# A change to a kernel

A Trainium2 kernel in raw Bass. Each change is traced through the code before it is run; then its result is given, and at the end why.

## The inputs

The reference program's inputs, by name, type and shape:

~~~text
L0_attn_x: float32 [2, 1024, 128]
L0_attn_Wq: float32 [128, 128]
L0_attn_Wk: float32 [128, 128]
L0_attn_Wv: float32 [128, 128]
L0_attn_Wo: float32 [128, 128]
L0_attn_lq1: float32 [4]
L0_attn_lk1: float32 [4]
L0_attn_lq2: float32 [4]
L0_attn_lk2: float32 [4]
L0_attn_rms_w: float32 [8]
L0_ffn_W_r: float32 [128, 128]
L0_ffn_W_k: float32 [128, 128]
L0_ffn_W_v: float32 [128, 128]
L0_ffn_mu_r: float32 [128]
L0_ffn_mu_k: float32 [128]
~~~

## The kernel

This version passes the check below. Parts that the changes do not touch are left out, as marked.

~~~python
import math
from contextlib import ExitStack
import concourse.bass as bass
from concourse import mybir
F32 = mybir.dt.float32
BF16 = mybir.dt.bfloat16
ALU = mybir.AluOpType
ACT = mybir.ActivationFunctionType
AX = mybir.AxisListType
P = 128
BANK = 512
HEADS = 16
D = P // HEADS // 2
VW = 2 * D
SUBS = 4
PAIR = 2
HALF = 256
STRIP = 32
VPAD = STRIP // 2
LAMBDA_INIT = 0.8 - 0.6 * math.exp(-0.3 * 12)
RMS_EPS = 1e-5
LN_EPS = 1e-5
NEG = -1e30
TERMS = [(0, 1), (0, 2), (0, 0), (1, 0), (2, 0), (1, 1)]
FILL = len(TERMS) * D
COARSE = FILL + 2
ROWS = COARSE + 3
MAX_UNITS = [
    ([(P * i, i, i, 1) for i in range(4)], True, (4, 0, 4)),
    ([(P * i, 4 + i, 4 + i, 1) for i in range(4)], True, (4, 16, 4)),
    ([(0, 4, 0, 4)], False, (1, 17, 1)),
    ([(0, 5, 0, 4)], False, (1, 21, 1)),
    ([(0, 6, 0, 4)], False, (1, 25, 1)),
    ([(0, 7, 0, 4)], False, (1, 29, 1)),
    ([(0, 2, 0, 2), (256, 6, 4, 2)], False, (2, 9, 17)),
    ([(0, 3, 0, 2), (256, 7, 4, 2)], False, (2, 13, 17)),
    ([(0, 1, 0, 1), (128, 3, 2, 1), (256, 5, 4, 1), (384, 7, 6, 1)], False, (4, 7, 8)),
]
NU = len(MAX_UNITS)
MSLOTS = 4
QUADS = [
    [(0, 0, 0, 512)],
    [(0, 1, 0, 384), (0, 3, 384, 128)],
    [(0, 2, 0, 256), (1, 6, 256, 256)],
    [(1, 0, 0, 512)],
    [(1, 1, 0, 512)],
    [(1, 2, 0, 512)],
    [(1, 3, 0, 512)],
    [(1, 4, 0, 512)],
    [(1, 5, 0, 384), (1, 7, 384, 128)],
]
NQ = len(QUADS)
FIRST_HALF = 3
DIAG = [[col for c, kb, col, w in parts if kb // 4 == c] for parts in QUADS]
NSEL = sum(map(len, DIAG))
SEL_BY = [sum(map(len, DIAG[: k + 1])) for k in range(NQ)]
BLOCKS_OF = [(0, 3), (1, 2)]
def sum_pieces(k):
    pieces = []
    for c, kb, col, w in QUADS[k]:
        first = 4 - w // P
        for ab, own in enumerate(BLOCKS_OF):
            blocks = [q for q in own if q >= first]
            if blocks:
                cols = [col + P * (q - first) for q in blocks]
                pieces.append((c, kb, ab, 2 - len(blocks), cols))
    return pieces
EARLY = 6
assert EARLY < NU
TAKE_AT, TURN_AT, MAXIMA_AT = 3, 5, 6
LAG = 4
HALF_AT = LAG + FIRST_HALF
NORM_STEPS = 13
EX_BANKS = 3
def ex_slot(b, i):
    return 2 * b + i + 2 * (b > TURN_AT) + (b > MAXIMA_AT)
SUMS_SLOT = ex_slot(TURN_AT, 1) + 1
MAXIMA_SLOT = ex_slot(MAXIMA_AT, 1) + 1
RING = ex_slot(NQ - 1, 1) + 1
assert RING % EX_BANKS == 0
TILE_AT = {ex_slot(b, i): 2 * b + i for b in range(NQ) for i in range(2)}
def wait(eng, sem, value):
    if isinstance(value, int) and value <= 0:
        return
    eng.wait_ge(sem, value)
def build(nc, x, Wq, Wk, Wv, Wo, lq1, lk1, lq2, lk2, rms_w, W_r, W_k, W_v, mu_r, mu_k, out):
    B, S, _ = x.shape
    NB = S // P
    NT = B * NB
    NCH = NT * P // BANK
    GPB = 2 * HEADS // SUBS
    NG = B * GPB
    NSUB = NG * SUBS
    NPAIR = NSUB // PAIR
    SCALE = D ** -0.5
    q_rows = nc.dram_tensor("q_rows", (NSUB, STRIP, S), BF16, kind="Internal").ap()
    k_rows = nc.dram_tensor("k_rows", (NSUB, STRIP, S), BF16, kind="Internal").ap()
    w_bounce = nc.dram_tensor("w_bounce", (HEADS, VW), F32, kind="Internal").ap()
# ... lines 99 to 102 left out
    q_fill = nc.dram_tensor("q_fill", (STRIP - FILL, S), BF16, kind="Internal").ap()
    k_fill = nc.dram_tensor("k_fill", (STRIP - FILL, S), BF16, kind="Internal").ap()
    HEAD = 2 * SUBS * D
    ROW_LOADS = 16 * 2
    x_tiles = x.rearrange("b (n p) c -> p (b n) c", p=P)
    out_tiles = out.rearrange("b (n p) c -> p (b n) c", p=P)
    with ExitStack() as ctx:
        def sb(name, shape, dt=F32):
            return ctx.enter_context(nc.sbuf_tensor(name, shape, dt))
        def sem(name):
            return ctx.enter_context(nc.semaphore(name))
# ... lines 114 to 118 left out
        w_cur = sb("w_cur", [P, 2, P])
        w_both = sb("w_both", [P, 2, P])
        x_step = sb("x_step", [P, BANK])
        x_mixed = [sb(f"x_mixed{i}", [P, 2, BANK]) for i in range(2)]
        w_prev = sb("w_prev", [P, 2, P])
        wvT = sb("wvT", [P, P])
        mu = sb("mu", [P, 2])
        mu1 = sb("mu1", [P, 2])
        rms_col = sb("rms_col", [P, 1])
        rms_scaled = sb("rms_scaled", [P, 1])
# ... lines 129 to 142 left out
        parts = [[sb(f"part_{w}{a}", [P, B, S], BF16) for a in range(3)] for w in "qk"]
        rest = sb("rest", [P, 4, BANK])
        v_all = sb("v_all", [P, NG * NB * 2 * VW])
        v_grp = [sb(f"v_grp{i}", [P, NB, 2, STRIP + VPAD]) for i in range(2)]
# ... lines 147 to 149 left out
        ke = [sb(f"ke{i}", [P, S], BF16) for i in range(2)]
        max_strips, exp_strips = slice(PAIR * STRIP, P), slice(0, PAIR * STRIP)
        part_max = [sb(f"part_max{i}", [P, PAIR, NB * MSLOTS]) for i in range(2)]
        row_max = sb("row_max", [P, PAIR * NB])
        turn_max = sb("turn_max", [P, P // (PAIR * NB), PAIR * NB], BF16)
        max_rows = sb("max_rows", [2 * PAIR * NB, P], BF16)
        e_buf = sb("e_buf", [P, NQ, PAIR, BANK])
        o_rows = [sb(f"o_rows{i}", [P, HALF]) for i in range(2)]
        o_tok = [sb(f"o_tok{i}", [P, NB * SUBS, VW + 1]) for i in range(2)]
# ... lines 159 to 174 left out
        ex = ctx.enter_context(nc.psum_tensor("ex", [P, EX_BANKS, BANK], F32))
        acc = ctx.enter_context(nc.psum_tensor("acc", [P, BANK], F32))
        mx = [ctx.enter_context(nc.psum_tensor(f"mx{i}", [P, 2, BANK], F32)) for i in range(2)]
        wide = [mx[0][:, 0, :], mx[0][:, 1, :], mx[1][:, 0, :], mx[1][:, 1, :]]
        narrow = [ex[:, 0, :], ex[:, 1, :], ex[:, 2, :], acc[:]]
        main = [wide[0], wide[1], wide[2], wide[0]]
        side = [wide[2], ex[:, 2, :], ex[:, 0, :], ex[:, 1, :]]
        last_acc = wide[3][:, 0:HALF]
        pairs = o_scaled[:].rearrange("p (a s x) w -> p a s (x w)", s=2, x=4)
        attn_chunks = attn[:].rearrange("p (h i b c) w -> p c b h i w", h=2, i=2, b=2)
        r_rms_chunks = r_rms[:].rearrange("p (h i b c) -> p c b h i", h=2, i=2, b=2).unsqueeze(5)\
            .broadcast_to([P, 2, 2, 2, 2, VW])
        attn_blocks = attn_n[:].rearrange("p (c q n h w) -> p n c h q w", c=2, q=NB // 2, n=NG, h=2)
        half_pairs = o_scaled[:].rearrange("p (a s b c) w -> p c a s b w", s=2, b=2, c=2)
        attn_halves = attn[:].rearrange("p (a b c) w -> p c a b w", b=2, c=2)
        def attn_out(n, c, ab):
            first, last = BLOCKS_OF[ab]
            return attn_blocks[:, n, c, :, first:last + 1:last - first, :]
        def mx_of(n, pr, m):
            return mx[(m + pr) % 2]
        names = """x_in0 x_in1 wqk_in wv_in w_in small_in bounce_in rms_in
                   ident fills_set fills_in mask_set vpad_set xcol_set
                   xt_done xt_copied_a xt_copied_d proj_done hi_done rest_done mid_done lo_done
                   v_done v_copied_a v_copied_d wt_done mu_ready wt_scaled lam_dots lam_exped lam_done rms_done
                   rows_head rows_b0 rows_b1 qkm_in0 qkm_in1 qke_in0 qke_in1 max_rows_in v_grp_set parts_set
                   max_scored maxed combined max_split max_turned max_copied
                   scored exped masked summed acc_copied acc_turned o_stored
                   normed_d attn_ready a_turned a_copied a_projected y_added stats1 x1_ready
                   x1_turned x1_copied x_stepped x_mixed k_scored r_scored k_relued r_gated k_squared o_scored z_scaled z_ready
                   stats2 rooted1 rooted2 half_set half_steps half_rooted half_stored shifted2 quad_seen
                   values_seen norm_seen norm_steps lam_paired out_ready rest_ready
                   out_stored""".split()
        s = {n: sem(n) for n in names}
        s_qkm = [s["qkm_in0"], s["qkm_in1"]]
        s_qke = [s["qke_in0"], s["qke_in1"]]
        def pair_of_chunks(t):
            return t[:].rearrange("p b t -> p (b t)").bitcast(F32).rearrange("p (c t) -> p c t", c=2)
        attnT, k_relu, k_act = map(pair_of_chunks, parts[0])
        r_tanh, z0 = map(pair_of_chunks, parts[1][0:2])
        y = xT[:].rearrange("p (t c) -> p t c", t=NT)
        z = y
        res = v_all[:].rearrange("p (t c) -> p t c", t=NT)
        st1 = sb("st1", [P, NT, 6])
        mv1 = sb("mv1", [P, NT, 2])
        ve1 = sb("ve1", [P, NT])
        rs1 = sb("rs1", [P, NT])
        x1 = sb("x1", [P, NT, P])
        x1T = sb("x1T", [P, B, 1 + S])
        st2 = sb("st2", [P, NT, 6])
        mv2 = sb("mv2", [P, NT, 2])
# ... lines 225 to 230 left out
        def load_max_rows(sp, n, pr):
            wait(sp, s["max_scored"], NU * (n - 1))
            sp.dma_start(qm[pr][max_strips, :], q_pair[n]).then_inc(s_qkm[pr], 16)
            sp.dma_start(km[pr][max_strips, :], k_pair[n]).then_inc(s_qkm[pr], 16)
        def load_exp_rows(sp, n, pr):
            wait(sp, s["scored"], 2 * NQ * (n - 1))
            sp.dma_start(qe[pr][exp_strips, :], q_pair[n]).then_inc(s_qke[pr], 16)
            sp.dma_start(ke[pr][exp_strips, :], k_pair[n]).then_inc(s_qke[pr], 16)
        def place_maxima(sp, n, pr, visit):
            wait(sp, s_qke[pr], ROW_LOADS * (visit + 1))
            wait(sp, s["max_copied"], n + 1)
            for e in range(2):
                sp.dma_start(qe[pr][FILL + e:PAIR * STRIP:STRIP, :].rearrange("j (q t) -> j q t", t=P),
                             max_rows[PAIR * NB * e:PAIR * NB * (e + 1), :]).then_inc(s["max_rows_in"], 16)
        def write_part(eng, w, part, b, own, done):
            subs = slice((b * P + own.start) // D, (b * P + own.stop) // D)
            eng.wait_ge(s[("hi_done", "mid_done", "lo_done")[part]], 4 * (b + 1))
            for i in (i for i, term in enumerate(TERMS) if term[w] == part):
                eng.dma_start((q_parts, k_parts)[w][subs, :, i, :], parts[w][part][own, b, :]).then_inc(done, 16)
        def write_parts(eng, b, own, done):
            for part in range(3):
                for w in range(2):
                    write_part(eng, w, part, b, own, done)
        @block.sync
        def _(sp):
            sp.dma_start(x_tok[:, 0:NB, :], x_tiles[:, 0:NB, :]).then_inc(s["x_in0"], 16)
            sp.dma_start(x_tok[:, NB:NT, :], x_tiles[:, NB:NT, :]).then_inc(s["x_in1"], 16)
            sp.dma_start(wo_sb[:], Wo).then_inc(s["w_in"], 16)
            for i, w in enumerate((W_r, W_k, W_v)):
                sp.dma_start(wf_sb[:, i, :], w).then_inc(s["w_in"], 16)
            def fill_rows(b, done):
                subs = slice(NSUB // B * b, NSUB // B * (b + 1))
                for target, fill in ((q_rows, q_fill), (k_rows, k_fill)):
                    sp.dma_start(target[subs, FILL:STRIP, :],
                                 fill.unsqueeze(0).broadcast_to([NSUB // B, STRIP - FILL, S])).then_inc(done, 16)
            sp.wait_ge(s["fills_set"], 9)
            for rows, fills in ((q_fill, q_fills), (k_fill, k_fills)):
                sp.dma_start(rows, fills[:].rearrange("r b c t -> r (b c t)")).then_inc(s["fills_in"], 16)
            for i, m in enumerate((mu_r, mu_k)):
                sp.dma_start(mu[:, i:i + 1], m.unsqueeze(1)).then_inc(s["small_in"], 16)
            for i, l in enumerate((lq1, lq2, lk1, lk2)):
                sp.dma_start(lam_in[:, i, :], l.partition_broadcast(P)).then_inc(s["small_in"], 16)
# ... lines 273 to 286 left out
            def pair(n, pr, g):
                if not isinstance(n, int) or n + 3 < NPAIR:
                    load_max_rows(sp, n + 3, 1 - pr)
                if not isinstance(n, int) or n + 1 < NPAIR:
                    place_maxima(sp, n + 1, 1 - pr, g + pr)
                if not isinstance(n, int) or n + 2 < NPAIR:
                    load_exp_rows(sp, n + 2, pr)
            def group(g):
                pair(2 * g, 0, g)
                pair(2 * g + 1, 1, g)
            def write_second(part):
                for w in range(2):
                    write_part(sp, w, part, 1, slice(0, P), s["rows_b1"])
# ... lines 300 to 322 left out
        def value_place(ch):
            b, kb = ch // 2, ch % 2 * 4
            return v_all[:].rearrange("p (b g k w) -> p b k g w", b=B, g=GPB, k=NB)[:, b, kb:kb + 4]
        v_view = v_all[:].rearrange("p (n k h w) -> p n k h w", n=NG, k=NB, h=2)
        @block.gpsimd
        def _(pool):
# ... lines 329 to 365 left out
            for i in range(2):
                pool.memset(v_grp[i][:, :, :, VPAD + VW:VPAD + VW + 1], 1.0).then_inc(s["vpad_set"], 1)
            pool.memset(x1T[:, :, 0:1], 0.0).then_inc(s["xcol_set"], 1)
            pool.memset(minus_half[:], -0.5).then_inc(s["half_set"], 1)
            pool.memset(eps_tile[:], VW * RMS_EPS).then_inc(s["half_set"], 1)
            pool.wait_ge(s["half_set"], 2)
            pool.wait_ge(s["vpad_set"], 4)
            def stage_values(n, par):
                if not isinstance(n, int) or n > 1:
                    pool.wait_ge(s["summed"], 2 * NQ * (n - 1)).then_inc(s["values_seen"], 1)
                pool.tensor_copy(v_grp[par][:, :, :, VPAD:VPAD + VW], v_view[:, n]).then_inc(s["v_grp_set"], 1)
# ... lines 377 to 380 left out
            def normalise(n, par):
                def seen(i):
                    wait(pool, s["norm_steps"], NORM_STEPS * n + i)
# ... lines 384 to 390 left out
                pool.wait_ge(s["o_stored"], 2 * n + 2).then_inc(s["norm_seen"], 1)
                pool.tensor_tensor(by_lam, den[0], lam, ALU.mult).then_inc(s["norm_steps"], 1)
                pool.tensor_tensor(scaled[:, 0], tok[:, 0, :, :, 0:VW], wide_den[1], ALU.mult)\
                    .then_inc(s["norm_steps"], 1)
                pool.tensor_tensor(both, den[0], den[1], ALU.mult).then_inc(s["norm_steps"], 1)
                seen(1)
                pool.tensor_tensor(scaled[:, 1], tok[:, 1, :, :, 0:VW], wide_den[0], ALU.mult)\
                    .then_inc(s["norm_steps"], 1)
                seen(3)
                pool.tensor_tensor(den_eps[:], den_both[:], eps_tile[:], ALU.mult).then_inc(s["norm_steps"], 1)
                seen(5)
                pool.tensor_tensor(eps_den[:], den_eps[:], den_both[:], ALU.mult).then_inc(s["norm_steps"], 1)
                pool.tensor_tensor(attn[:].rearrange("p (a x) w -> p a (x w)", x=4), pairs[:, :, 0],
                                   pairs[:, :, 1], ALU.add)\
                    .then_inc(s["norm_steps"], 1)
                seen(7)
                pool.tensor_tensor(attn_sq[:], attn[:], attn[:], ALU.mult).then_inc(s["norm_steps"], 1)
                seen(8)
                pool.tensor_tensor(sq4[:], attn_sq[:, :, 0:4], attn_sq[:, :, 4:8], ALU.add)\
                    .then_inc(s["norm_steps"], 1)
                seen(9)
                pool.tensor_tensor(sq2[:], sq4[:, :, 0:2], sq4[:, :, 2:4], ALU.add).then_inc(s["norm_steps"], 1)
                seen(10)
                pool.tensor_tensor(sq1[:], sq2[:, :, 0], sq2[:, :, 1], ALU.add).then_inc(s["norm_steps"], 1)
                seen(11)
                pool.tensor_tensor(sq_eps[:], sq1[:], eps_den[:], ALU.add).then_inc(s["norm_steps"], 1)
            def place_attn(n):
                wait(pool, s["norm_steps"], NORM_STEPS * n + 12)
                pool.tensor_tensor(r_rms[:], sq_eps[:], minus_half[:], ALU.pow).then_inc(s["norm_steps"], 1)
                pool.wait_ge(s["norm_steps"], NORM_STEPS * (n + 1)).then_inc(s["norm_seen"], 1)
                for c in range(2):
                    for ab in range(2):
                        pool.tensor_tensor(attn_out(n, c, ab), attn_chunks[:, c, ab], r_rms_chunks[:, c, ab],
                                           ALU.mult).then_inc(s["attn_ready"], 1)
            def pair(g, par, pr):
                n = 2 * g + pr
# ... lines 427 to 446 left out
            def group(g, par):
                pair(g, par, 0)
                pair(g, par, 1)
            def root_half(c):
                pool.wait_ge(s["half_steps"], 7 * c + 7)
                pool.tensor_tensor(r_rms[:, c::2], sq_eps[:, c::2], minus_half[:, c::2], ALU.pow)\
                    .then_inc(s["half_rooted"], 1)
            def root(ch, ve, rs, stats, rooted):
                pool.wait_ge(stats, 9 * ch + 9)
                tiles = slice(4 * ch, 4 * ch + 4)
                pool.tensor_tensor(rs[:, tiles], ve[:, tiles], minus_half[:, tiles], ALU.pow).then_inc(rooted, 1)
            def root_and_shift(ch, ve, rs, neg_mean, shift, stats, rooted, shifted):
                root(ch, ve, rs, stats, rooted)
                pool.wait_ge(rooted, ch + 1)
                tiles = slice(4 * ch, 4 * ch + 4)
                pool.tensor_tensor(shift[:, tiles], rs[:, tiles], neg_mean[:, tiles], ALU.mult).then_inc(shifted, 1)
            def root1(ch):
                root(ch, ve1, rs1, s["stats1"], s["rooted1"])
            def root2(ch):
                root_and_shift(ch, ve2, rs2, nm2, shift2, s["stats2"], s["rooted2"], s["shifted2"])
# ... lines 467 to 477 left out
        def _(pe):
# ... lines 479 to 520 left out
            def turn_maxima(n, bank):
                pe.wait_ge(s["max_split"], n + 1)
                pe.transpose(ex[:, bank, :].bitcast(BF16)[:, 0:P],
                             turn_max[:].rearrange("p e r -> p (e r)"), identb[:]).then_inc(s["max_turned"], 1)
# ... lines 525 to 565 left out
            def turn_sums(count, pr, turned):
                pe.wait_ge(s["acc_copied"], count)
                for i in range(2):
                    last = pe.transpose(turned[:, P * i:P * (i + 1)], o_rows[pr][:, P * i:P * (i + 1)], identf[:])
                last.then_inc(s["acc_turned"], 1)
            def turn_x(ch):
                for t in range(4 * ch, 4 * ch + 4):
                    last = pe.transpose(wide[ch][:, P * (t % 4):P * (t % 4 + 1)], x_tok[:, t, :], identf[:])
                last.then_inc(s["xt_done"], 1)
            def project_qk(m):
                ch = m // 2
                wait(pe, s["rest_done"], m - 3)
                pe.matmul(narrow[m % 4], (wq_sb, wk_sb)[m % 2][:], xT[:, BANK * ch:BANK * (ch + 1)], start=True,
                          stop=True).then_inc(s["proj_done"], 1)
            def project_v(ch):
                pe.wait_ge(s["wv_in"], 16)
                for t in range(4 * ch, 4 * ch + 4):
                    last = pe.matmul(wide[ch][:, P * (t % 4):P * (t % 4 + 1)], xT[:, P * t:P * (t + 1)], wv_sb[:],
                                     start=True, stop=True)
                last.then_inc(s["v_done"], 1)
            def turn_weights():
                pe.wait_ge(s["w_in"], 16 * 4)
                for i in range(3):
                    last = pe.transpose(acc[:, P * i:P * (i + 1)], wf_sb[:, i, :], identf[:])
                last.then_inc(s["wt_done"], 1)
# ... lines 591 to 626 left out
            def turn_attn(ch):
                pe.wait_ge(s["attn_ready"], (4 * GPB, 4 * GPB, 4 * NG - 2, 4 * NG)[ch])
                if ch == 0:
                    pe.wait_ge(s["maxed"], NU * NPAIR - 1)
                if ch == 3:
                    pe.wait_ge(s["z_scaled"], 1)
                for i in range(4):
                    t = 4 * ch + i
                    last = pe.transpose(main[ch][:, P * i:P * (i + 1)], attn_tiles[:, t // NB, t % NB, :],
                                        identf[:])
                last.then_inc(s["a_turned"], 1)
            def project(ch):
                pe.wait_ge(s["rms_done"], 2)
                pe.wait_ge(s["a_copied"], ch + 1)
                for i in range(4):
                    last = pe.matmul(main[ch][:, P * i:P * (i + 1)], attnT[:, ch % 2, P * i:P * (i + 1)],
                                     wo_scaled[:], start=True, stop=True)
                last.then_inc(s["a_projected"], 1)
            def turn_x1(ch):
                pe.wait_ge(s["x1_ready"], ch + 1)
                for i in range(4):
                    last = pe.transpose(main[ch][:, P * i:P * (i + 1)], x1[:, 4 * ch + i, :], identf[:])
                last.then_inc(s["x1_turned"], 1)
            def ffn_k(ch):
                b, t0 = ch * BANK // S, ch * BANK % S
                if ch < 2:
                    pe.wait_ge(s["x_mixed"], 2 * ch + 1)
                    pe.matmul(main[ch], w_both[:, 1, :], x_mixed[ch][:, 1, :], start=True, stop=True)\
                        .then_inc(s["k_scored"], 1)
                    return
                pe.wait_ge(s["xcol_set"], 1)
                pe.wait_ge(s["x1_copied"], ch + 1)
                pe.matmul(main[ch], w_cur[:, 1, :], x1T[:, b, 1 + t0:1 + t0 + BANK], start=True, stop=False)
                pe.matmul(main[ch], w_prev[:, 1, :], x1T[:, b, t0:t0 + BANK], start=False, stop=True)\
                    .then_inc(s["k_scored"], 1)
            def ffn_r(ch):
                b, t0 = ch * BANK // S, ch * BANK % S
                if ch < 2:
                    pe.wait_ge(s["x_mixed"], 2 * ch + 2)
                for i in range(4):
                    o = side[ch][:, P * i:P * (i + 1)]
                    t1 = t0 + P * i
                    if ch < 2:
                        last = pe.matmul(o, x_mixed[ch][:, 0, P * i:P * (i + 1)], w_both[:, 0, :], start=True, stop=True)
                        continue
                    pe.matmul(o, x1T[:, b, 1 + t1:1 + t1 + P], w_cur[:, 0, :], start=True, stop=False)
                    last = pe.matmul(o, x1T[:, b, t1:t1 + P], w_prev[:, 0, :], start=False, stop=True)
                last.then_inc(s["r_scored"], 1)
            def ffn_o(ch):
                pe.wait_ge(s["k_squared"], ch + 1)
                for i in range(4):
                    last = pe.matmul(main[ch][:, P * i:P * (i + 1)], k_act[:, ch % 2, P * i:P * (i + 1)], wvT[:],
                                     start=True, stop=True)
                last.then_inc(s["o_scored"], 1)
            beside = {(0, 2): [(turn_attn, 0), (turn_attn, 1)], (0, 3): [(project, 0)],
                      (0, 4): [(project, 1)], (0, 7): [(turn_x1, 0)], (0, 8): [(turn_x1, 1)],
                      (1, 1): [(ffn_k, 0)], (1, 2): [(ffn_r, 0)], (1, 4): [(ffn_o, 0)]}
            def pair(g, par, pr):
                static = isinstance(g, int)
                n = 2 * g + pr
                nxt, prev = (g + pr, 1 - pr), (g - 1 + pr, 1 - pr)
                for b in range(NQ):
                    m = b + EARLY
                    if m < NU and not (static and n + 1 >= NPAIR):
                        max_unit(*nxt, m)
                    if m >= NU and not (static and n + 2 >= NPAIR):
                        max_unit(g + 1, pr, m - NU)
                    score_burst(g, pr, b)
                    if b == MAXIMA_AT and not (static and n + 1 >= NPAIR):
                        place_free(n, MAXIMA_SLOT)
                        turn_maxima(n + 1, MAXIMA_SLOT % EX_BANKS)
                    if b == TURN_AT and not (static and n == 0):
                        place_free(n, SUMS_SLOT)
                        turn_sums(n, 1 - pr, ex[:, SUMS_SLOT % EX_BANKS, 0:HALF])
# ... lines 701 to 704 left out
                    elif not (static and n == 0):
                        sum_burst(prev[0], par if pr == 1 else 1 - par, 1 - pr, NQ - LAG + b)
                    if static and g == NG - 1:
                        for stage, ch in beside.get((pr, b), []):
                            stage(ch)
            def group(g, par):
                pair(g, par, 0)
                pair(g, par, 1)
# ... lines 713 to 740 left out
        def _(act):
            for weights, source in ((wq_sb, Wq), (wk_sb, Wk)):
                act.dma_start(weights[:], source).then_inc(s["wqk_in"], 16)
            act.dma_start(wv_sb[:], Wv).then_inc(s["wv_in"], 16)
            def copy_maxima(n, bank):
                wait(act, s["max_rows_in"], 32 * n)
                act.wait_ge(s["max_turned"], n + 1)
                nc.scalar.copy(max_rows[:], ex[:, bank, :].bitcast(BF16)[0:2 * PAIR * NB, 0:P])\
                    .then_inc(s["max_copied"], 1)
            def high(m):
                act.wait_ge(s["proj_done"], m + 1)
                hi = parts[m % 2][0][:].rearrange("p b t -> p (b t)")[:, BANK * (m // 2):BANK * (m // 2 + 1)]
                nc.scalar.activation(hi, narrow[m % 4], ACT.Copy, scale=SCALE if m % 2 == 0 else 1.0)\
                    .then_inc(s["hi_done"], 1)
            def middle(m):
                act.wait_ge(s["rest_done"], m + 1)
                nc.scalar.copy(parts[m % 2][1][:].rearrange("p b t -> p (b t)")[:, BANK * (m // 2):BANK * (m // 2 + 1)],
                               rest[:, m % 4, :]).then_inc(s["mid_done"], 1)
            def copy_values(ch):
                act.wait_ge(s["v_done"], ch + 1)
                nc.scalar.copy(value_place(ch), wide[ch].rearrange("p (k g w) -> p k g w", k=4, g=GPB))\
                    .then_inc(s["v_copied_a"], 1)
            act.wait_ge(s["xt_done"], 1)
            nc.scalar.copy(xT[:, 0:BANK], wide[0]).then_inc(s["xt_copied_a"], 1)
            high(0)
            for m in range(1, 4):
# ... lines 767 to 769 left out
            for w, part in ((1, 1), (1, 2), (0, 2)):
                write_part(act, w, part, 0, slice(0, HEAD), s["rows_head"])
            high(4)
            high(5)
# ... lines 774 to 780 left out
            middle(7)
            act.wait_ge(s["lam_dots"], 2)
            nc.scalar.activation(lam_exp[:], lam_sum[:], ACT.Exp).then_inc(s["lam_exped"], 1)
            act.wait_ge(s["wt_done"], 1)
            nc.scalar.activation(wvT[:], acc[:, 2 * P:3 * P], ACT.Copy, scale=0.5)
            act.wait_ge(s["mu_ready"], 1)
            for i in range(2):
                src = acc[:, P * i:P * (i + 1)]
                nc.scalar.activation(w_cur[:, i, :], src, ACT.Copy, scale=mu[:, i:i + 1])
                nc.scalar.activation(w_prev[:, i, :], src, ACT.Copy, scale=mu1[:, i:i + 1])
                last = nc.scalar.copy(w_both[:, i, :], src)
            last.then_inc(s["wt_scaled"], 1)
            copy_maxima(0, 2)
            def take_sums(n, pr):
                act.wait_ge(s["summed"], NQ * (n + 1))
                wait(act, s["acc_turned"], n - 1)
                nc.scalar.copy(o_rows[pr][:], acc[:, 0:HALF]).then_inc(s["acc_copied"], 1)
            def store_sums(g, par, pr, turned):
                act.wait_ge(s["acc_turned"], 2 * g + pr + 1)
                wait(act, s["norm_steps"], NORM_STEPS * (g - 1))
                nc.scalar.copy(o_tok[par][:, 16 * pr:16 * (pr + 1), :],
                               turned.rearrange("p (a w) -> p a w", w=VPAD)[:, :, 0:VW + 1])\
                    .then_inc(s["o_stored"], 1)
            def take_half(c):
                act.wait_ge(s["summed"], NQ * (NPAIR - 1) + (FIRST_HALF if c == 0 else NQ))
                act.wait_ge(s["acc_turned"], NPAIR - 1)
                nc.scalar.copy(o_rows[1 - c][:], acc[:, 0:HALF] if c == 0 else last_acc)\
                    .then_inc(s["acc_copied"], 1)
            def store_half(c):
                act.wait_ge(s["acc_turned"], NPAIR + c)
                act.wait_ge(s["norm_steps"], NORM_STEPS * (NG - 2))
                turned = (acc[:, 0:HALF] if c == 0 else last_acc).rearrange("p (a c w) -> p c a w", c=2, w=VPAD)
                nc.scalar.copy(o_tok[1][:, 16:32].rearrange("p (a c) w -> p c a w", c=2)[:, c],
                               turned[:, c, :, 0:VW + 1]).then_inc(s["half_stored"], 1)
            def copy_attn(ch):
                act.wait_ge(s["a_turned"], ch + 1)
                nc.scalar.copy(attnT[:, ch % 2, :], main[ch]).then_inc(s["a_copied"], 1)
            def copy_x1(ch):
                b, t0 = ch * BANK // S, ch * BANK % S
                act.wait_ge(s["x1_turned"], ch + 1)
                nc.scalar.copy(x1T[:, b, 1 + t0:1 + t0 + BANK], main[ch]).then_inc(s["x1_copied"], 1)
            def relu_k(ch):
                act.wait_ge(s["k_scored"], ch + 1)
                nc.scalar.activation(k_relu[:, ch % 2, :], main[ch], ACT.Relu).then_inc(s["k_relued"], 1)
            def gate_r(ch):
                act.wait_ge(s["r_scored"], ch + 1)
                nc.scalar.activation(r_tanh[:, ch % 2, :], side[ch], ACT.Tanh, scale=0.5).then_inc(s["r_gated"], 1)
            def apply_norm(src, rs, shift, dst, ch, shifted, ready, count=4):
                act.wait_ge(shifted, ch + 1)
                for i in range(count):
                    t = 4 * ch + i
                    last = nc.scalar.activation(dst[:, t, :], src[:, t, :], ACT.Identity, bias=shift[:, t:t + 1],
                                                scale=rs[:, t:t + 1])
                last.then_inc(ready, 1)
            def apply2(ch, count=4):
                apply_norm(z, rs2, shift2, res, ch, s["shifted2"], s["out_ready"], count)
            beside = {(0, 2): [(copy_attn, 0), (copy_attn, 1)], (0, 7): [(copy_x1, 0)],
                      (0, 8): [(copy_x1, 1)], (1, 1): [(relu_k, 0)], (1, 2): [(gate_r, 0)]}
            def pair(g, par, pr):
                static = isinstance(g, int)
                n = 2 * g + pr
                for b in range(NQ):
                    if not (static and n == 0):
                        act.wait_ge(s["summed"], NQ * (n - 1) + b + 1)
                    if b == HALF_AT and static and n == NPAIR - 1:
                        take_half(0)
                    for i in range(PAIR):
                        if (b, i) == (HALF_AT, 1) and static and n == NPAIR - 1:
                            store_half(0)
                        if (b, i) == (TAKE_AT, 1) and not (static and n == 0):
                            take_sums(n - 1, 1 - pr)
                        act.wait_ge(s["scored"], 2 * NQ * n + 2 * b + i + 1)
                        nc.scalar.activation(e_buf[:, b, i, :], ex[:, ex_slot(b, i) % EX_BANKS, :],
                                             ACT.Exp).then_inc(s["exped"], 1)
                    if b == MAXIMA_AT and not (static and n + 1 >= NPAIR):
                        copy_maxima(n + 1, MAXIMA_SLOT % EX_BANKS)
                    if b == TURN_AT and not (static and n == 0):
                        store_sums(g - 1 + pr, par if pr == 1 else 1 - par, 1 - pr,
                                   ex[:, SUMS_SLOT % EX_BANKS, 0:HALF])
                    if static and g == NG - 1:
                        for stage, ch in beside.get((pr, b), []):
                            stage(ch)
            def group(g, par):
                pair(g, par, 0)
                pair(g, par, 1)
            group(0, 0)
            group(1, 1)
            with act.Fori(1, NG // 2 - 1) as i:
                group(2 * i, 0)
                group(2 * i + 1, 1)
            group(NG - 2, 0)
            group(NG - 1, 1)
            take_half(1)
            store_half(1)
            copy_attn(2)
            relu_k(1)
            gate_r(1)
            copy_attn(3)
            apply2(0)
            copy_x1(2)
            relu_k(2)
            gate_r(2)
            copy_x1(3)
            relu_k(3)
            gate_r(3)
            apply2(1)
            apply2(2)
            apply2(3, 1)
        @block.vector
        def _(dve):
            def copy_x(ch):
                dve.wait_ge(s["xt_done"], ch + 1)
                nc.vector.tensor_copy(xT[:, BANK * ch:BANK * (ch + 1)], wide[ch]).then_inc(s["xt_copied_d"], 1)
            def remainder(m):
                dve.wait_ge(s["hi_done"], m + 1)
                wait(dve, s["lo_done"], m - 3)
                hi = parts[m % 2][0][:].rearrange("p b t -> p (b t)")[:, BANK * (m // 2):BANK * (m // 2 + 1)]
                nc.vector.scalar_tensor_tensor(out=rest[:, m % 4, :], in0=narrow[m % 4],
                                               scalar=SCALE if m % 2 == 0 else 1.0, in1=hi, op0=ALU.mult,
                                               op1=ALU.subtract).then_inc(s["rest_done"], 1)
            def low(m):
                dve.wait_ge(s["mid_done"], m + 1)
                cols = slice(BANK * (m // 2), BANK * (m // 2 + 1))
                mid, lo = (parts[m % 2][a][:].rearrange("p b t -> p (b t)")[:, cols] for a in (1, 2))
                nc.vector.tensor_tensor(lo, rest[:, m % 4, :], mid, ALU.subtract).then_inc(s["lo_done"], 1)
            def lambda_dots():
                dve.wait_ge(s["small_in"], 16 * 6)
                nc.vector.tensor_tensor(lam_prod[:], lam_in[:, 0:2, :], lam_in[:, 2:4, :], ALU.mult)\
                    .then_inc(s["lam_dots"], 1)
                dve.wait_ge(s["lam_dots"], 1)
                nc.vector.tensor_reduce(lam_sum[:], lam_prod[:], AX.X, ALU.add).then_inc(s["lam_dots"], 1)
                nc.vector.tensor_scalar(mu1[:], mu[:], -1.0, 1.0, ALU.mult, ALU.add).then_inc(s["mu_ready"], 1)
            def lambda_pairs():
                dve.wait_ge(s["lam_exped"], 1)
                nc.vector.scalar_tensor_tensor(out=lam_neg[:], in0=lam_exp[:, 1:2], scalar=-LAMBDA_INIT,
                                               in1=lam_exp[:, 0:1], op0=ALU.add, op1=ALU.subtract)\
                    .then_inc(s["lam_done"], 1)
                dve.wait_ge(s["lam_done"], 1)
                lam_view = lam_pair[:].rearrange("p (a s x) -> p s a x", s=2, x=4)
                nc.vector.memset(lam_view[:, 0], 1.0).then_inc(s["lam_paired"], 1)
                nc.vector.tensor_copy(lam_view[:, 1], lam_neg[:].unsqueeze(2).broadcast_to([P, NB * SUBS // 8, 4]))\
                    .then_inc(s["lam_paired"], 1)
# ... lines 923 to 937 left out
            def max_unit(g, pr, m):
                n = 2 * g + pr
                _, _, (a, at, step) = MAX_UNITS[m]
                dve.wait_ge(s["max_scored"], NU * n + m + 1)
                if m == 0:
                    wait(dve, s["combined"], 2 * (n - 1))
                target = part_max[pr][:, :, at:at + step * (a - 1) + 1:step]
                nc.vector.tensor_reduce(target, mx_of(n, pr, m)[:].rearrange("p s (a b) -> p s a b", a=a),
                                        AX.X, ALU.max).then_inc(s["maxed"], 1)
            def combine(n, par):
                dve.wait_ge(s["maxed"], NU * (n + 1))
                blocks = part_max[par][:].rearrange("p j (q i) -> p (j q) i", i=MSLOTS)
                nc.vector.tensor_reduce(row_max[:], blocks, AX.X, ALU.max).then_inc(s["combined"], 1)
                wait(dve, s["max_turned"], n)
                nc.vector.tensor_reduce(turn_max[:, 0], blocks, AX.X, ALU.max).then_inc(s["combined"], 1)
            def split_low(n):
                dve.wait_ge(s["combined"], 2 * n + 2)
                nc.vector.tensor_tensor(turn_max[:, 1], row_max[:], turn_max[:, 0], ALU.subtract)\
                    .then_inc(s["max_split"], 1)
# ... lines 957 to 972 left out
            def burst(g, par, pr, b):
                static = isinstance(g, int)
                n = 2 * g + pr
                m = b + EARLY
                if m < NU:
                    max_unit(g + pr, 1 - pr, m)
                elif not (static and n + 2 >= NPAIR):
                    max_unit(g + 1, pr, m - NU)
                if m == NU:
                    combine(n + 1, 1 - pr)
                if m == NU + 1:
                    split_low(n + 1)
            def group(g, par):
                for pr in range(PAIR):
                    for b in range(NQ):
                        burst(g, par, pr, b)
# ... lines 989 to 996 left out
            def norm_stats(src, st, mv, ve, nm, ch, stats, between=None):
# ... lines 998 to 1004 left out
                dve.wait_ge(stats, 9 * ch + 8)
                tiles = slice(4 * ch, 4 * ch + 4)
                if nm is not None:
                    nc.vector.tensor_scalar(nm[:, tiles], mv[:, tiles, 0], -1.0, None, ALU.mult)
                nc.vector.tensor_scalar(ve[:, tiles], mv[:, tiles, 1], LN_EPS, None, ALU.add).then_inc(stats, 1)
            def apply_norm(src, mv, rs, dst, ch, rooted, ready, first=0):
                dve.wait_ge(rooted, ch + 1)
                for i in range(first, 4):
                    t = 4 * ch + i
                    last = nc.vector.tensor_scalar(dst[:, t, :], src[:, t, :], mv[:, t, 0:1], rs[:, t:t + 1],
                                                   ALU.subtract, ALU.mult)
                last.then_inc(ready, 1)
            def apply1(ch):
                apply_norm(y, mv1, rs1, x1, ch, s["rooted1"], s["x1_ready"])
            def apply2(ch, first):
                apply_norm(z, mv2, rs2, res, ch, s["rooted2"], s["rest_ready"], first)
            def norm_attn(ch, between=None):
                dve.wait_ge(s["a_projected"], ch + 1)
                nc.vector.tensor_tensor(y[:, 4 * ch:4 * ch + 4, :], main[ch].rearrange("p (t c) -> p t c", t=4),
                                        x_tok[:, 4 * ch:4 * ch + 4, :], ALU.add).then_inc(s["y_added"], 1)
                dve.wait_ge(s["y_added"], ch + 1)
                norm_stats(y, st1, mv1, ve1, None, ch, s["stats1"], between)
            def mix_x(ch):
                b, t0 = ch * BANK // S, ch * BANK % S
                dve.wait_ge(s["xcol_set"], 1)
                dve.wait_ge(s["x1_copied"], ch + 1)
                wait(dve, s["x_mixed"], 2 * ch)
                now, past = x1T[:, b, 1 + t0:1 + t0 + BANK], x1T[:, b, t0:t0 + BANK]
                nc.vector.tensor_tensor(x_step[:], now, past, ALU.subtract).then_inc(s["x_stepped"], 1)
                dve.wait_ge(s["x_stepped"], ch + 1)
                for i in (1, 0):
                    nc.vector.scalar_tensor_tensor(out=x_mixed[ch][:, i, :], in0=x_step[:], scalar=mu[:, i:i + 1],
                                                   in1=past, op0=ALU.mult, op1=ALU.add).then_inc(s["x_mixed"], 1)
            def square_k(ch):
                dve.wait_ge(s["k_relued"], ch + 1)
                nc.vector.tensor_tensor(k_act[:, ch % 2, :], k_relu[:, ch % 2, :], k_relu[:, ch % 2, :], ALU.mult)\
                    .then_inc(s["k_squared"], 1)
            def gate_ffn(ch):
                dve.wait_ge(s["o_scored"], ch + 1)
                dve.wait_ge(s["r_gated"], ch + 1)
                nc.vector.scalar_tensor_tensor(out=z0[:, ch % 2, :], in0=r_tanh[:, ch % 2, :], scalar=1.0,
                                               in1=main[ch], op0=ALU.add, op1=ALU.mult)\
                    .then_inc(s["z_scaled"], 1)
            def norm_ffn(ch, between=None):
                dve.wait_ge(s["z_scaled"], ch + 1)
                nc.vector.tensor_tensor(z[:, 4 * ch:4 * ch + 4, :], z0[:, ch % 2, :].rearrange("p (t c) -> p t c", t=4),
                                        x1[:, 4 * ch:4 * ch + 4, :], ALU.add).then_inc(s["z_ready"], 1)
                dve.wait_ge(s["z_ready"], ch + 1)
                norm_stats(z, st2, mv2, ve2, nm2, ch, s["stats2"], between)
            def normalise_half(c):
                def seen(i):
                    dve.wait_ge(s["half_steps"], 7 * c + i)
                dve.wait_ge(s["o_stored"], NPAIR - 1)
                dve.wait_ge(s["half_stored"], c + 1)
                if c == 0:
                    dve.wait_ge(s["attn_ready"], 4 * (NG - 1))
                nc.vector.reciprocal(r_den[:, c::2], o_tok[1][:, c::2, VW]).then_inc(s["half_steps"], 1)
                seen(1)
                nc.vector.tensor_tensor(r_lam[:, c::2], r_den[:, c::2], lam_pair[:, c::2], ALU.mult)\
                    .then_inc(s["half_steps"], 1)
                seen(2)
                nc.vector.tensor_tensor(o_scaled[:, c::2], o_tok[1][:, c::2, 0:VW],
                                        r_lam[:, c::2].unsqueeze(2).broadcast_to([P, NB * SUBS // 2, VW]),
                                        ALU.mult).then_inc(s["half_steps"], 1)
                seen(3)
                nc.vector.tensor_tensor(attn_halves[:, c], half_pairs[:, c, :, 0], half_pairs[:, c, :, 1], ALU.add)\
                    .then_inc(s["half_steps"], 1)
                seen(4)
                nc.vector.tensor_tensor(attn_sq[:, c::2], attn[:, c::2], attn[:, c::2], ALU.mult)\
                    .then_inc(s["half_steps"], 1)
                seen(5)
                nc.vector.tensor_reduce(sq1[:, c::2], attn_sq[:, c::2], AX.X, ALU.add).then_inc(s["half_steps"], 1)
                seen(6)
                nc.vector.tensor_scalar(sq_eps[:, c::2], sq1[:, c::2], VW * RMS_EPS, None, ALU.add)\
                    .then_inc(s["half_steps"], 1)
            def place_half(c):
                dve.wait_ge(s["half_rooted"], c + 1)
                for ab in range(2):
                    nc.vector.tensor_tensor(attn_out(NG - 1, c, ab), attn_chunks[:, c, ab], r_rms_chunks[:, c, ab],
                                            ALU.mult).then_inc(s["attn_ready"], 1)
            dve.wait_ge(s["rms_in"], 16)
            nc.vector.tensor_scalar(rms_scaled[:], rms_col[:], (1.0 - LAMBDA_INIT) * VW ** 0.5, None, ALU.mult)\
                .then_inc(s["rms_done"], 1)
            dve.wait_ge(s["rms_done"], 1)
            dve.wait_ge(s["w_in"], 16 * 4)
            nc.vector.tensor_scalar(wo_scaled[:], wo_sb[:], rms_scaled[:], None, ALU.mult).then_inc(s["rms_done"], 1)
            norm_attn(0)
            norm_attn(1)
            apply1(0)
            apply1(1)
            mix_x(0)
            mix_x(1)
            square_k(0)
            gate_ffn(0)
            norm_ffn(0)
            normalise_half(0)
            place_half(0)
            normalise_half(1)
            norm_attn(2, lambda: place_half(1))
            square_k(1)
            apply1(2)
            norm_attn(3)
            gate_ffn(1)
            apply1(3)
            square_k(2)
            norm_ffn(1)
            gate_ffn(2)
            norm_ffn(2, lambda: square_k(3))
            gate_ffn(3)
            norm_ffn(3)
            apply2(3, 1)
_INS = ["L0_attn_x", "L0_attn_Wq", "L0_attn_Wk", "L0_attn_Wv", "L0_attn_Wo", "L0_attn_lq1", "L0_attn_lk1",
        "L0_attn_lq2", "L0_attn_lk2", "L0_attn_rms_w", "L0_ffn_W_r", "L0_ffn_W_k", "L0_ffn_W_v",
        "L0_ffn_mu_r", "L0_ffn_mu_k"]
def kernel(**inputs):
    import numpy as _np
    import concourse.bacc as _bacc
    from concourse import mybir as _mybir
    from concourse.bass_utils import run_bass_kernel_spmd as _run
    nc = _bacc.Bacc("TRN2", target_bir_lowering=False, num_devices=1)
    arrays, args = {}, []
    for name in _INS:
        a = _np.ascontiguousarray(inputs[name])
        arrays[f"in_{name}"] = a
        args.append(nc.dram_tensor(f"in_{name}", a.shape, _mybir.dt.from_np(a.dtype), kind="ExternalInput").ap())
    shape = inputs["L0_attn_x"].shape
    args.append(nc.dram_tensor("out_0", shape, _mybir.dt.float32, kind="ExternalOutput").ap())
    build(nc, *args)
    r = _run(nc, [arrays], core_ids=[0])
    return r.results[0]["out_0"]
~~~

## The check

Each version is built for the chip and then run in the instruction-level simulator with its race detector on. The run must end, and the outputs must be finite and agree with the reference within bounds. A version can fail by a data race, a semaphore race, a deadlock, NaN or inf, wrong values, a read of memory that it has not written, or a refusal by the build. The simulator fills memory that was never written with NaN and refuses most reads of bytes that still belong to an earlier tile.

## Change 1, to the kernel above

~~~diff
--- before.py
+++ after.py
@@ -50,6 +50,7 @@
     [(1, 5, 0, 384), (1, 7, 384, 128)],
 ]
 NQ = len(QUADS)
+HALF_CHUNKS = (slice(0, 256), slice(256, 512))
 FIRST_HALF = 3
 DIAG = [[col for c, kb, col, w in parts if kb // 4 == c] for parts in QUADS]
 NSEL = sum(map(len, DIAG))
@@ -67,7 +68,7 @@
     return pieces
 EARLY = 6
 assert EARLY < NU
-TAKE_AT, TURN_AT, MAXIMA_AT = 3, 5, 6
+TAKE_AT, TURN_AT, MAXIMA_AT = 3, 7, 6
 LAG = 4
 HALF_AT = LAG + FIRST_HALF
 NORM_STEPS = 13
@@ -200,7 +201,7 @@
                    max_scored maxed combined max_split max_turned max_copied
                    scored exped masked summed acc_copied acc_turned o_stored
                    normed_d attn_ready a_turned a_copied a_projected y_added stats1 x1_ready
-                   x1_turned x1_copied x_stepped x_mixed k_scored r_scored k_relued r_gated k_squared o_scored z_scaled z_ready
+                   x1_turned x1_copied x_stepped x_scaled x_mixed k_scored r_scored k_relued r_gated k_squared o_scored z_scaled z_ready
                    stats2 rooted1 rooted2 half_set half_steps half_rooted half_stored shifted2 quad_seen
                    values_seen norm_seen norm_steps lam_paired out_ready rest_ready
                    out_stored""".split()
@@ -661,13 +662,13 @@
                     .then_inc(s["k_scored"], 1)
             def ffn_r(ch):
                 b, t0 = ch * BANK // S, ch * BANK % S
-                if ch < 2:
-                    pe.wait_ge(s["x_mixed"], 2 * ch + 2)
+                if ch < 3:
+                    pe.wait_ge(s["x_mixed"], 2 * ch + 2 if ch < 2 else 5)
                 for i in range(4):
                     o = side[ch][:, P * i:P * (i + 1)]
                     t1 = t0 + P * i
-                    if ch < 2:
-                        last = pe.matmul(o, x_mixed[ch][:, 0, P * i:P * (i + 1)], w_both[:, 0, :], start=True, stop=True)
+                    if ch < 3:
+                        last = pe.matmul(o, x_mixed[ch % 2][:, 0, P * i:P * (i + 1)], w_both[:, 0, :], start=True, stop=True)
                         continue
                     pe.matmul(o, x1T[:, b, 1 + t1:1 + t1 + P], w_cur[:, 0, :], start=True, stop=False)
                     last = pe.matmul(o, x1T[:, b, t1:t1 + P], w_prev[:, 0, :], start=False, stop=True)
@@ -675,6 +676,8 @@
             def ffn_o(ch):
                 pe.wait_ge(s["k_squared"], ch + 1)
                 for i in range(4):
+                    if (ch, i) == (3, 2):
+                        pe.wait_ge(s["k_squared"], 5)
                     last = pe.matmul(main[ch][:, P * i:P * (i + 1)], k_act[:, ch % 2, P * i:P * (i + 1)], wvT[:],
                                      start=True, stop=True)
                 last.then_inc(s["o_scored"], 1)
@@ -819,11 +822,22 @@
                 b, t0 = ch * BANK // S, ch * BANK % S
                 act.wait_ge(s["x1_turned"], ch + 1)
                 nc.scalar.copy(x1T[:, b, 1 + t0:1 + t0 + BANK], main[ch]).then_inc(s["x1_copied"], 1)
+            def scale_x():
+                act.wait_ge(s["x1_copied"], 3)
+                act.wait_ge(s["x_mixed"], 4)
+                nc.scalar.activation(x_step[:], x1T[:, 1, 1:1 + BANK], ACT.Copy, scale=mu[:, 0:1])\
+                    .then_inc(s["x_scaled"], 1)
             def relu_k(ch):
                 act.wait_ge(s["k_scored"], ch + 1)
+                if ch == 3:
+                    for cols in HALF_CHUNKS:
+                        nc.scalar.activation(k_relu[:, 1, cols], main[ch][:, cols], ACT.Relu).then_inc(s["k_relued"], 1)
+                    return
                 nc.scalar.activation(k_relu[:, ch % 2, :], main[ch], ACT.Relu).then_inc(s["k_relued"], 1)
             def gate_r(ch):
                 act.wait_ge(s["r_scored"], ch + 1)
+                if ch == 3:
+                    act.wait_ge(s["z_scaled"], 2)
                 nc.scalar.activation(r_tanh[:, ch % 2, :], side[ch], ACT.Tanh, scale=0.5).then_inc(s["r_gated"], 1)
             def apply_norm(src, rs, shift, dst, ch, shifted, ready, count=4):
                 act.wait_ge(shifted, ch + 1)
@@ -878,6 +892,7 @@
             copy_attn(3)
             apply2(0)
             copy_x1(2)
+            scale_x()
             relu_k(2)
             gate_r(2)
             copy_x1(3)
@@ -1035,7 +1050,21 @@
                 for i in (1, 0):
                     nc.vector.scalar_tensor_tensor(out=x_mixed[ch][:, i, :], in0=x_step[:], scalar=mu[:, i:i + 1],
                                                    in1=past, op0=ALU.mult, op1=ALU.add).then_inc(s["x_mixed"], 1)
+            def mix_r():
+                dve.wait_ge(s["xcol_set"], 1)
+                dve.wait_ge(s["mu_ready"], 1)
+                dve.wait_ge(s["r_scored"], 1)
+                dve.wait_ge(s["x1_copied"], 3)
+                dve.wait_ge(s["x_scaled"], 1)
+                nc.vector.scalar_tensor_tensor(out=x_mixed[0][:, 0, :], in0=x1T[:, 1, 0:BANK], scalar=mu1[:, 0:1],
+                                               in1=x_step[:], op0=ALU.mult, op1=ALU.add).then_inc(s["x_mixed"], 1)
             def square_k(ch):
+                if ch == 3:
+                    for i, cols in enumerate(HALF_CHUNKS):
+                        dve.wait_ge(s["k_relued"], 4 + i)
+                        nc.vector.tensor_tensor(k_act[:, 1, cols], k_relu[:, 1, cols], k_relu[:, 1, cols], ALU.mult)\
+                            .then_inc(s["k_squared"], 1)
+                    return
                 dve.wait_ge(s["k_relued"], ch + 1)
                 nc.vector.tensor_tensor(k_act[:, ch % 2, :], k_relu[:, ch % 2, :], k_relu[:, ch % 2, :], ALU.mult)\
                     .then_inc(s["k_squared"], 1)
@@ -1104,9 +1133,10 @@
             square_k(1)
             apply1(2)
             norm_attn(3)
-            gate_ffn(1)
+            mix_r()
             apply1(3)
             square_k(2)
+            gate_ffn(1)
             norm_ffn(1)
             gate_ffn(2)
             norm_ffn(2, lambda: square_k(3))
~~~

### Trace

1. The diff, in order.
 - `HALF_CHUNKS`: two column slices, 0:256 and 256:512.
 - `TURN_AT` 5 to 7: `ex_slot`, `SUMS_SLOT`, `MAXIMA_SLOT`, banks of `ex`, the burst of `turn_sums` and `store_sums`.
 - New semaphore `x_scaled`.
 - `ffn_r`: chunk 2 reads `x_mixed[0][:, 0]` and `w_both`, with a wait for `x_mixed` 5.
 - `ffn_o`: for chunk 3, a wait for `k_squared` 5 before piece 2.
 - `scale_x` on ACT: writes `x_step`, reads `x1T` and `mu`.
 - `relu_k(3)`: two halves, two increments. `gate_r(3)`: wait for `z_scaled` 2.
 - ACT tail: `scale_x()` after `copy_x1(2)`.
 - `mix_r` on DVE: writes `x_mixed[0][:, 0]`.
 - `square_k(3)`: two halves. `mix_r()` replaces `gate_ffn(1)` in the order, and `gate_ffn(1)` follows `square_k(2)`.

2. Slot arithmetic. Before: bursts 0 to 5 take slots 0 to 11, sums 12, gap 13, burst 6 takes 14 and 15, maxima 16, then 17 to 20. Now burst 6 takes 12 and 13, `MAXIMA_SLOT` is 14, burst 7 takes 15 and 16, `SUMS_SLOT` is 17, slot 18 is the gap, and burst 8 takes 19 and 20. `RING` is 21 and `assert RING % EX_BANKS == 0` holds. No slot number repeats. Both maxima and sums now fall in bank 2. Slot 17 follows slot 14 there, and slot 20 follows slot 17.
 The waits for those reuses are in `place_free`, whose body is left out. The old layout also had a sums slot, a maxima slot and a gap as predecessors (12 before 15, 16 before 19, 13 before 16). Nothing printed shows the new order going wrong, nor proves it right.

3. Does the later turn block the last pair (pair 31, with `HALF_AT` = 4 + 3 = 7)? ACT at burst 7 first runs `take_half(0)`, which waits for `summed` 9 * 31 + 3 and `acc_turned` 31. The 31st turn is now issued by PE at its own burst 7, after `score_burst(7)`. Slots 15 and 16 follow slots 12 and 13, the tiles of burst 6, which ACT exponentiates before `take_half(0)`. `turn_sums` needs `acc_copied` 31, given at ACT burst 3. The printed chain reaches `acc_turned` 31 without needing exp of burst 7. The half turn itself lies in left-out lines. No printed cycle.

4. Ordinary pairs: ACT's `store_sums` moves to the end of burst 7, matching PE's turn, so `o_stored` counts are unchanged and only arrive later. `take_sums(n)` waits `acc_turned` n - 1, which guards `acc` and `o_rows`. Where `normalise` is called on the pool is left out. Its wait for `o_stored` 2n + 2 needs ACT burst 7 of a pair, and of that pair's masks PE before that point needs only those of quads 0 to 2.

5. `scale_x`: operands are fp32 SBUF plus a `[P, 1]` scale, the form already used for `w_cur`. `mu` is ready, because ACT passed `mu_ready` 1 earlier. The last readers of `x_step` are the four mixing operations. `act.wait_ge(s["x_mixed"], 4)` covers them, and `x1_copied` 3 covers the read of `x1T[:, 1, 1:513]`.

6. `mix_r`: computes past * (1 - mu) + mu * now for chunk 2 (b = 1, t0 = 0). That equals the old form past + mu * (now - past), and `w_both` is the unscaled weight, so the product matches `w_cur` plus `w_prev`. Past column 0 is the memset column, waited for by `xcol_set`. Overwriting `x_mixed[0][:, 0]` needs `ffn_r(0)` finished, and `r_scored` 1 says so. The increment makes `x_mixed` 5, which is exactly what `ffn_r(2)` waits for. All increments of `x_mixed` come from DVE.

7. Can `mix_r` stall for ever? It needs `x_scaled`, thus `copy_x1(2)`, thus `apply1(2)`, which DVE issues before `norm_attn(3)`. ACT reaches it after `copy_attn(3)` and `apply2(0)`, whose inputs come from `norm_attn(2)`'s era and `norm_ffn(0)`. `turn_attn(3)` asks only for `z_scaled` 1, from `gate_ffn(0)`. The chain runs forward. PE's tail order is left out.

8. Moving `gate_ffn(1)`: it reads `main[1]` (`wide[1]`), `r_tanh[:, 1]`, and writes `z0[:, 1]`. No later chunk uses `wide[1]`. `gate_r(3)` overwrites `r_tanh[:, 1]`, and the new wait for `z_scaled` 2 stands before it. `norm_ffn(1)` still follows the gate. `square_k(3)` overwrites `k_act[:, 1]`, read by `ffn_o(1)`, and `gate_ffn(1)`'s wait for `o_scored` 2 still precedes it on DVE. For a cycle: `gate_ffn(1)` now waits behind `square_k(2)`, which needs `k_relued` 3, from `relu_k(2)`, and ACT issues that before `gate_r(3)`. None is seen.

9. Counts of the halves. `k_relued`: chunks 0 to 2 give 1, 2, 3, the halves 4 and 5. `square_k(3)` waits 4, then 5. `k_squared`: 1, 2, 3, then 4 and 5. `ffn_o(3)` waits `ch + 1` = 4, does pieces 0 and 1 (columns 0:256), then waits 5 for pieces 2 and 3. As SBUF data, each piece reads finished columns.

10. What of the output bank of `ffn_o(3)`? It writes `main[3][:, P * i:P * (i + 1)]`, and `main[3]` is `wide[0]`, one full PSUM bank. `relu_k(3)` reads the same bank: first half 0:256, second half 256:512. The released sequence is: ACT half 0 raises `k_relued` to 4; DVE squares it and raises `k_squared` to 4; PE passes `pe.wait_ge(s["k_squared"], ch + 1)` and writes `main[3][:, 0:128]`. Half 1 of the relu need not be finished: its increment is `k_relued` 5, which reaches PE only through `k_squared` 5, waited for at `(ch, i) == (3, 2)`.
 Do the disjoint columns save it? The bytes are disjoint. The Trainium skill's PSUM page states that a TensorE write and a ScalarE read of one bank and quadrant collide even at disjoint columns, with wrong data for the reader. All 128 partitions are used, so every quadrant is shared.

11. Was that guarded before? The old `relu_k(3)` was one instruction, so `k_squared` 4 implied that ACT had finished with the bank. The kernel otherwise keeps live partial results in separate banks: `last_acc` lies in `wide[3]` although `acc` has 256 free columns. In time the second relu probably ends near the end of the square, so an actual overlap is narrow, yet no wait orders the pair. DVE issues `square_k(3)` from inside `norm_ffn(2, ...)`, which may delay it but adds no wait for `k_relued` 5 in the printed lines. The callback place in `norm_stats` is left out; it cannot put a wait between the first square's increment and PE.

12. Weighing. The mixing rewrite, counters and moved gate close on printed lines. The slot move is the largest unseen risk, resting on `place_free`. The one fault the code shows is the missing order between ACT's second relu read and PE's first two output pieces in bank `wide[0]`. A checker that treats PSUM by bank should report it; one that compares only bytes or observed timing would let it pass. The forecast is a PSUM bank conflict at the last chunk.

Verdict before the run: it fails with a data race (chance of passing: 32 in 100).

### Result

The version failed with a data race.

~~~text
PsumBankConflict: PSUM bank conflict (core 0): PE WRITE(mx0) and the earlier Activation READ(mx0) both use PSUM bank 4, partitions 0-31, and nothing orders them: the earlier instruction is Activation instruction #729 and engine PE is only synchronized with Activation instructions through #728.
Prior Instruction I-4631 : ACT Activation out=[dt.float32@part_q1_set+768:[[1024, 128], [1, 256]]] in=[dt.float32@mx0_set+256:[[1024, 128], [1, 256]], 0, 1, 0] func=ActivationFunctionType.Relu  update:S[k_relued]++1
Current Instruction I-3595 :  PE Matmult wait:S[k_squared]>=4 out=[dt.float32@mx0_set:[[1024, 128], [1, 128]]] in=[dt.float32@wvT_set:[[128, 128], [1, 128]], dt.float32@part_q2_set+512:[[1024, 128], [1, 128]]] start_tensor_calc=True stop_tensor_calc=True tile_size=(128, 128) tile_position=(0, 0) 
~~~

## Trying a fix

Step 10 found this: bank 4 is `main[3]`, in `mx0`; Activation #729, reading from `mx0_set+256`, is the second half of `relu_k(3)`, and `k_squared` 4 orders PE only through #728. PE needs `k_relued` 5 before piece 0; the square's split can stay.

~~~diff
--- before.py
+++ after.py
@@ -675,4 +675,6 @@
                 last.then_inc(s["r_scored"], 1)
             def ffn_o(ch):
+                if ch == 3:
+                    pe.wait_ge(s["k_relued"], 5)
                 pe.wait_ge(s["k_squared"], ch + 1)
                 for i in range(4):
~~~

`k_relued` reaches 5 only when both relu halves have read `main[3]`, so every output piece comes later. Piece 2 already depended on that increment through `k_squared` 5, so the earlier wait should add no cycle, provided nothing ACT needs is tied to the first two pieces, and none is printed. Pieces 0 and 1 still need only the first square. The remaining risk is a later fault in the tail that the stop hid. Chance of passing: 90 in 100.

The patched version passed the check.

The pass confirms that `k_relued` 5 closes the reported conflict and that no second fault was hidden in the simulated tail; the patched version was not run on a chip. The patch cures the fault and keeps both splits. It gives up the overlap of the first two output pieces with the second relu. A wait for `k_relued` 5 before the first half of `square_k(3)` would also serve, but would hold back that square too.

## Why change 1 failed

The deciding rule, which the Trainium skill's PSUM page states, is that two engines on one bank and quadrant collide even at disjoint columns. Before the change one relu and one square covered all columns, so `k_squared` 4 implied that ACT had left the bank. A chip does not arbitrate: an overlap gives a collision error and wrong data for the reader. By the skill's timing formulas it is unlikely here (not run).

The trace in hindsight. The forecast was right, and steps 10 and 11 decided it.

Step 7 is false where it says "`turn_attn(3)` asks only for `z_scaled` 1": it also waits for `attn_ready` `4 * NG`, which is 64. No cycle follows, since `place_half(1)` is handed to `norm_attn(2)`, ahead of `mix_r()`.

Two smaller slips changed nothing. Step 4 says that the wait for `acc_turned` n - 1 in `take_sums` guards `acc` and `o_rows`. It guards only `o_rows`, which `turn_sums` reads; the copy's read of `acc` is ordered by the wait for `summed`. Step 5 calls fp32 SBUF plus a `[P, 1]` scale the form used for `w_cur`, but `w_cur` is made from `acc`, which is PSUM; `apply_norm` on ACT is the printed use with an SBUF input.

Steps 2, 3, 4 and 7 rested partly on left-out lines (`place_free`, the half turn, the `normalise` call, PE's tail). The patched version keeps the slot move, the moved gate and `mix_r`, so its pass settles those doubts for the simulator only.

To carry over. When one engine's read of a PSUM bank is split into halves with an increment each, check that every access by another engine to that bank and quadrant is ordered before or after each half, directly or through a chain of waits, even where the columns are disjoint.
